# A change to a kernel

A Trainium2 kernel in Tile for eight cores. Each change is traced through the code before it is run; then its result is given, and at the end why.

## The inputs

From the reference program:

~~~python
kernel_name = 'mk_prb_d1_jaxref_r8_b21353'
~~~

The reference program's inputs, by name, type and shape, before any split over the cores:

~~~text
L0_attn_x: bfloat16 [1, 1024, 256]
L0_attn_Wqkv: bfloat16 [256, 768]
L0_attn_Wproj: bfloat16 [256, 256]
L0_attn_lambda_q1: bfloat16 [8]
L0_attn_lambda_k1: bfloat16 [8]
L0_attn_lambda_q2: bfloat16 [8]
L0_attn_lambda_k2: bfloat16 [8]
L0_ffn_w_gating: bfloat16 [2, 256, 1024]
L0_ffn_w_linear: bfloat16 [1024, 256]
~~~

## The kernel

This version passes the check below.

~~~python
import math
import concourse.bass as bass
from concourse import mybir
BF = mybir.dt.bfloat16
F32 = mybir.dt.float32
U16 = mybir.dt.uint16
U32 = mybir.dt.uint32
ACT = mybir.ActivationFunctionType
OP = mybir.AluOpType
AX = mybir.AxisListType
LAMBDA_INIT = 0.8 - 0.6 * math.exp(-0.3 * (2 - 1))
EPS = 1e-5
ALL8 = ("core_a", "core_b", "hbm")
C_GELU = math.sqrt(2.0 / math.pi)
TMIN = 2.0 ** -6
def input_shard_spec():
    return {
        "L0_attn_x": (None, ALL8, None),
        "L0_ffn_w_gating": (None, None, ALL8),
        "L0_ffn_w_linear": (ALL8, None),
    }
def kernel(tc, ins, outs):
    nc = tc.nc
    x = ins["L0_attn_x"]
    wqkv = ins["L0_attn_Wqkv"]
    wproj = ins["L0_attn_Wproj"]
    wg = ins["L0_ffn_w_gating"]
    wl = ins["L0_ffn_w_linear"]
    out = outs[0]
    with (
        tc.sbuf_pool(name="cst", bufs=1) as cp,
        tc.sbuf_pool(name="wrk", bufs=3) as wp,
        tc.psum_pool(name="ps", bufs=2) as pp,
    ):
        pid = nc.gpsimd.partition_id()
        x_sb = cp.tile([128, 256], BF, name="x_sb")
        nc.sync.dma_start(out=x_sb[:], in_=x[0])
        wcat = cp.tile([128, 768], BF, name="wcat")
        nc.sync.dma_start(
            out=wcat[:, 0:512].rearrange("p (g t f) -> p g t f", g=2, t=2),
            in_=wg.rearrange("g (t p) f -> p g t f", p=128),
        )
        nc.sync.dma_start(out=wcat[:, 512:768], in_=wl[:, :])
        wqkv_sb = cp.tile([128, 2, 768], BF, name="wqkv_sb")
        nc.scalar.dma_start(out=wqkv_sb[:], in_=wqkv.rearrange("(t p) f -> p t f", p=128))
        lam_sb = cp.tile([128, 4, 8], BF, name="lam_sb")
        for i, nm in enumerate(["L0_attn_lambda_q1", "L0_attn_lambda_q2", "L0_attn_lambda_k1", "L0_attn_lambda_k2"]):
            nc.sync.dma_start(out=lam_sb[:, i, :], in_=ins[nm][:].partition_broadcast(128))
        wproj_sb = cp.tile([128, 2, 256], BF, name="wproj_sb")
        nc.scalar.dma_start(out=wproj_sb[:], in_=wproj.rearrange("(t p) f -> p t f", p=128))
        ident = cp.tile([128, 128], BF, name="ident")
        nc.gpsimd.memset(ident[:], 0.0)
        nc.gpsimd.affine_select(out=ident[:], in_=ident[:], compare_op=OP.not_equal, fill=1.0,
                                base=0, pattern=[[-1, 128]], channel_multiplier=1)
        nhalf = cp.tile([128, 16], F32, name="nhalf")
        nc.gpsimd.memset(nhalf[:], -0.5)
        v_sb = cp.tile([128, 8, 2, 17], BF, name="v_sb")
        nc.vector.memset(v_sb[:], 1.0)
        wq_pad = cp.tile([128, 2, 4, 32], BF, name="wq_pad")
        wk_pad = cp.tile([128, 2, 4, 32], BF, name="wk_pad")
        nc.vector.memset(wq_pad[:], 0.0)
        nc.vector.memset(wk_pad[:], 0.0)
        wv = cp.tile([128, 2, 32], BF, name="wv")
        every_x = cp.tile([128, 8, 256], BF, name="every_x")
        wall = cp.tile([128, 8, 768], BF, name="wall")
        groups = [[0, 1, 2, 3], [4, 5, 6], [7]]
        steps = [1, 2, 3, 4, 4, 4, 4, 3, 3, 4, 4]
        dall = [cp.tile([128, len(g), 8, 32], BF, name=f"dall{i}") for i, g in enumerate(groups)]
        every_y = cp.tile([128, 8, 256], BF, name="every_y")
        SC = 1.0 / math.sqrt(8.0)
        KR = 1.0 / (1.0 - LAMBDA_INIT) ** 2
        with (
            tc.collective(
                replica_groups=[list(range(8))],
                shared_outs=[every_x[:], wall[:], every_y[:]] + [d[:] for d in dall],
                sems=3 + len(groups),
            ) as cc,
            tc.manual_schedule(),
        ):
            sems = cc.sems
            V = nc.vector
            st = cp.tile([128, 6], F32, name="st")
            V.bn_stats(out=st[:], in_=x_sb[:])
            mv = cp.tile([128, 2], F32, name="mv")
            V.bn_aggr(out=mv[:], in_=st[:])
            ve = cp.tile([128, 1], F32, name="ve")
            V.tensor_scalar(out=ve[:], in0=mv[:, 1:2], scalar1=EPS, scalar2=None, op0=OP.add)
            rstd = cp.tile([128, 1], F32, name="rstd")
            nc.gpsimd.tensor_tensor(out=rstd[:], in0=ve[:], in1=nhalf[:, 0:1], op=OP.pow)
            xnb = cp.tile([128, 256], BF, name="xnb")
            V.tensor_scalar(out=xnb[:], in0=x_sb[:], scalar1=mv[:, 0:1], scalar2=rstd[:],
                            op0=OP.subtract, op1=OP.mult)
            pt = pp.tile([128, 2, 128], BF, name="pt", tag="A", bufs=1)
            for t in range(2):
                nc.tensor.transpose(out=pt[:, t, :], in_=xnb[:, t * 128:(t + 1) * 128], identity=ident[:])
            xn = cp.tile([128, 256], F32, name="xn")
            V.tensor_scalar(out=xn[:], in0=x_sb[:], scalar1=mv[:, 0:1], scalar2=rstd[:],
                            op0=OP.subtract, op1=OP.mult)
            xnT = cp.tile([128, 256], BF, name="xnT")
            V.tensor_copy(out=xnT[:], in_=pt[:].rearrange("p a b -> p (a b)"))
            cc.remote_dma_broadcast_einops(every_x[:], xnT[:], remote_sem=sems[0], repeat="R p f -> S p R f")
            for dst, base in ((wq_pad, 0), (wk_pad, 128)):
                for t in range(2):
                    nc.gpsimd.tensor_copy(
                        out=dst[:, :, 2 * t:2 * t + 2, 0:8],
                        in_=wqkv_sb[:, :, bass.ds(pid * 16 + (base + 256 * t), 16)].rearrange("p k (h d) -> p k h d", h=2),
                    )
            nc.gpsimd.tensor_copy(out=wv[:], in_=wqkv_sb[:, :, bass.ds(pid * 32 + 512, 32)])
            wqe = cp.tile([128, 768], U16, name="wqe")
            wqm = cp.tile([128, 768], BF, name="wqm")
            wqs = cp.tile([128, 768], BF, name="wqs")
            wq8 = cp.tile([128, 768], BF, name="wq8")
            xe = cp.tile([128, 256], U32, name="xe")
            xm = cp.tile([128, 256], F32, name="xm")
            xs = cp.tile([128, 256], BF, name="xs")
            xq = cp.tile([128, 256], BF, name="xq")
            lp = cp.tile([128, 2, 8], F32, name="lp")
            ls = cp.tile([128, 2], F32, name="ls")
            le = cp.tile([128, 2], F32, name="le")
            nlam = cp.tile([128, 1], F32, name="nlam")
            V.tensor_scalar(out=wqe[:], in0=wcat[:].bitcast(U16), scalar1=0x7F80, scalar2=None, op0=OP.bitwise_and)
            V.tensor_scalar(out=xe[:], in0=xn[:].bitcast(U32), scalar1=0x7F800000, scalar2=None, op0=OP.bitwise_and)
            V.tensor_scalar(out=wqm[:], in0=wqe[:].bitcast(BF), scalar1=TMIN, scalar2=24.0, op0=OP.max, op1=OP.mult)
            V.tensor_scalar(out=xm[:], in0=xe[:].bitcast(F32), scalar1=TMIN, scalar2=24.0, op0=OP.max, op1=OP.mult)
            V.tensor_tensor(out=wqs[:], in0=wcat[:], in1=wqm[:], op=OP.add)
            V.tensor_tensor(out=xs[:], in0=xn[:], in1=xm[:], op=OP.add)
            V.tensor_tensor(out=wq8[:], in0=wqs[:], in1=wqm[:], op=OP.subtract)
            cc.remote_dma_broadcast_einops(wall[:], wq8[:], remote_sem=sems[1], repeat="R p f -> S p R f")
            V.tensor_tensor(out=xq[:], in0=xs[:], in1=xm[:], op=OP.subtract)
            V.tensor_tensor(out=lp[:], in0=lam_sb[:, 0:2, :], in1=lam_sb[:, 2:4, :], op=OP.mult)
            pt2 = pp.tile([128, 2, 128], BF, name="pt2", tag="A", bufs=1)
            for t in range(2):
                nc.tensor.transpose(out=pt2[:, t, :], in_=xq[:, t * 128:(t + 1) * 128], identity=ident[:])
            V.reduce_sum(out=ls[:], in_=lp[:], axis=AX.X)
            nc.scalar.activation(out=le[:], in_=ls[:], func=ACT.Exp)
            xqT = cp.tile([128, 2, 128], BF, name="xqT")
            V.tensor_copy(out=xqT[:], in_=pt2[:])
            V.tensor_tensor(out=nlam[:], in0=le[:, 1:2], in1=le[:, 0:1], op=OP.subtract)
            V.tensor_scalar(out=nlam[:], in0=nlam[:], scalar1=-LAMBDA_INIT, scalar2=None, op0=OP.add)
            cc.wait_inc(sems[0], 16, acquire=[every_x[:]])
            qT = cp.tile([128, 1024], BF, name="qT")
            kT = cp.tile([128, 1024], BF, name="kT")
            ex = every_x[:].rearrange("p r (t f) -> p r t f", t=2)
            def qk_proj(r0, r1, on_act):
                n = (r1 - r0) * 128
                ps = pp.tile([128, 2, 256], F32, name="ps", tag="B", bufs=1)
                for qk, w in enumerate((wq_pad, wk_pad)):
                    for t in range(2):
                        nc.tensor.matmul(ps[:, qk, 0:n], lhsT=w[:, t].rearrange("p a b -> p (a b)"),
                                         rhs=ex[:, r0:r1, t, :], start=(t == 0), stop=(t == 1))
                if on_act:
                    nc.scalar.copy(out=qT[:, r0 * 128:r1 * 128], in_=ps[:, 0, 0:n])
                else:
                    V.tensor_copy(out=qT[:, r0 * 128:r1 * 128], in_=ps[:, 0, 0:n])
                V.tensor_copy(out=kT[:, r0 * 128:r1 * 128], in_=ps[:, 1, 0:n])
            def v_proj():
                pv = pp.tile([128, 8, 32], F32, name="pv", tag="A", bufs=1)
                for r in range(8):
                    for t in range(2):
                        nc.tensor.matmul(pv[:, r, :], lhsT=ex[:, r, t, :], rhs=wv[:, t, :],
                                         start=(t == 0), stop=(t == 1))
                V.tensor_copy(out=v_sb[:, :, :, 0:16], in_=pv[:].rearrange("p r (h d) -> p r h d", h=2))
            blocks = [(i, j) for i in range(8) for j in [i] + list(range(i))]
            cuts = [0]
            for n in steps:
                cuts.append(cuts[-1] + n)
            assert cuts[-1] == len(blocks)
            acc = {}
            first = {}
            prs = {}
            gof = {i: gi for gi, g in enumerate(groups) for i in g}
            def scores(k):
                blk = blocks[cuts[k]:cuts[k + 1]]
                sus = [pp.tile([128, 2, 4, 128], F32, name="su", tag="S", bufs=3) for _ in range(2)]
                for bi, (i, j) in enumerate(blk):
                    for p in range(2):
                        for h in range(2):
                            r = 32 * (2 * p + h)
                            nc.tensor.matmul(sus[p][:, h, bi, :], lhsT=kT[r:r + 8, j * 128:(j + 1) * 128],
                                             rhs=qT[r:r + 8, i * 128:(i + 1) * 128], start=True, stop=True)
                prs[k] = []
                for p in range(2):
                    nb = len(blk)
                    pr = wp.tile([128, 2, 4, 128], BF, name="pr", tag="pr", bufs=6)
                    nc.scalar.activation(out=pr[:, :, 0:nb, :], in_=sus[p][:, :, 0:nb, :], func=ACT.Exp, scale=SC)
                    for bi, (i, j) in enumerate(blk):
                        if i == j:
                            nc.gpsimd.affine_select(out=pr[:, :, bi, :], in_=pr[:, :, bi, :], compare_op=OP.is_ge,
                                                    fill=0.0, base=0, pattern=[[0, 2], [1, 128]], channel_multiplier=-1)
                    prs[k].append(pr)
            def values(k, p):
                blk = blocks[cuts[k]:cuts[k + 1]]
                for bi, (i, j) in enumerate(blk):
                    gi = gof[i]
                    if gi not in acc:
                        acc[gi] = pp.tile([128, 28, 17], F32, name="acc", tag="A", bufs=1)
                    for h in range(2):
                        m = (i - groups[gi][0]) * 4 + 2 * p + h
                        nc.tensor.matmul(acc[gi][:, m, :], lhsT=prs[k][p][:, h, bi, :], rhs=v_sb[:, j, h, :],
                                         start=(gi not in first), stop=(j == max(i - 1, 0)), skip_group_check=True)
                        first[gi] = True
            def normalise(gi):
                g = groups[gi]
                n = len(g)
                a = acc[gi]
                rec = wp.tile([128, n * 4], F32, name="rec", tag="rec", bufs=2)
                V.reciprocal(out=rec[:], in_=a[:, 0:n * 4, 16])
                A = wp.tile([128, n * 4, 16], F32, name="A", tag="A", bufs=2)
                V.tensor_tensor(out=A[:], in0=a[:, 0:n * 4, 0:16],
                                in1=rec[:].unsqueeze(2).to_broadcast([128, n * 4, 16]), op=OP.mult)
                Av = A[:].rearrange("p (n t h) d -> p n t (h d)", n=n, t=2)
                df = wp.tile([128, n * 2, 16], F32, name="df", tag="df", bufs=2)
                V.scalar_tensor_tensor(out=df[:].rearrange("p (n h) d -> p n (h d)", n=n), in0=Av[:, :, 1, :],
                                       scalar=nlam[:], in1=Av[:, :, 0, :], op0=OP.mult, op1=OP.add)
                sq = wp.tile([128, n * 2, 16], F32, name="sq", tag="sq", bufs=2)
                V.tensor_tensor(out=sq[:], in0=df[:], in1=df[:], op=OP.mult)
                ss = wp.tile([128, n * 2], F32, name="ss", tag="ss", bufs=2)
                V.reduce_sum(out=ss[:], in_=sq[:], axis=AX.X)
                V.tensor_scalar(out=ss[:], in0=ss[:], scalar1=KR / 16.0, scalar2=KR * EPS, op0=OP.mult, op1=OP.add)
                rr = wp.tile([128, n * 2], F32, name="rr", tag="rr", bufs=2)
                nc.gpsimd.tensor_tensor(out=rr[:], in0=ss[:], in1=nhalf[:, 0:n * 2], op=OP.pow)
                return df, rr
            def send(gi, df, rr):
                n = len(groups[gi])
                dn = wp.tile([128, n * 32], BF, name="dn", tag=f"dn{gi}", bufs=1)
                V.tensor_tensor(out=dn[:].rearrange("p (m d) -> p m d", d=16), in0=df[:],
                                in1=rr[:].unsqueeze(2).to_broadcast([128, n * 2, 16]), op=OP.mult)
                cc.remote_dma_broadcast_einops(dall[gi][:], dn[:].rearrange("p (n f) -> p n f", n=n), remote_sem=sems[3 + gi],
                                               repeat="R p n f -> S p n R f")
            gu = cp.tile([128, 2, 8, 128], BF, name="gu")
            act = cp.tile([128, 1024], BF, name="act")
            actq = cp.tile([128, 1024], BF, name="actq")
            s1 = cp.tile([128, 1024], F32, name="s1")
            s2 = cp.tile([128, 1024], F32, name="s2")
            th = cp.tile([128, 1024], F32, name="th")
            ge = cp.tile([128, 1024], BF, name="ge")
            ae = cp.tile([128, 1024], U16, name="ae")
            am = cp.tile([128, 1024], BF, name="am")
            asm = cp.tile([128, 1024], BF, name="asm")
            def ffn_up(c):
                pg = pp.tile([128, 2, 2, 128], F32, name="pg", tag="B", bufs=1)
                for hh in range(2):
                    for g in range(2):
                        for t in range(2):
                            nc.tensor.matmul(pg[:, g, hh, :],
                                             lhsT=wall[:, 2 * c + hh, (g * 2 + t) * 128:(g * 2 + t + 1) * 128],
                                             rhs=xqT[:, t, :], start=(t == 0), stop=(t == 1))
                V.tensor_copy(out=gu[:, :, 2 * c:2 * c + 2, :], in_=pg[:])
            def ffn_gelu_a(f):
                sl = slice(f * 512, (f + 1) * 512)
                gg = gu[:, 0].rearrange("p a b -> p (a b)")[:, sl]
                V.tensor_tensor(out=s1[:, sl], in0=gg, in1=gg, op=OP.mult)
                V.tensor_scalar(out=s1[:, sl], in0=s1[:, sl], scalar1=0.044715, scalar2=1.0, op0=OP.mult, op1=OP.add)
                V.tensor_tensor(out=s2[:, sl], in0=s1[:, sl], in1=gg, op=OP.mult)
                nc.scalar.activation(out=th[:, sl], in_=s2[:, sl], func=ACT.Tanh, scale=C_GELU)
            def ffn_gelu_b(f):
                sl = slice(f * 512, (f + 1) * 512)
                gg = gu[:, 0].rearrange("p a b -> p (a b)")[:, sl]
                uu = gu[:, 1].rearrange("p a b -> p (a b)")[:, sl]
                V.scalar_tensor_tensor(out=ge[:, sl], in0=th[:, sl], scalar=1.0, in1=gg, op0=OP.add, op1=OP.mult)
                V.scalar_tensor_tensor(out=act[:, sl], in0=ge[:, sl], scalar=0.5, in1=uu, op0=OP.mult, op1=OP.mult)
                V.tensor_scalar(out=ae[:, sl], in0=act[:, sl].bitcast(U16), scalar1=0x7F80, scalar2=None, op0=OP.bitwise_and)
                V.tensor_scalar(out=am[:, sl], in0=ae[:, sl].bitcast(BF), scalar1=TMIN, scalar2=24.0, op0=OP.max, op1=OP.mult)
                V.tensor_tensor(out=asm[:, sl], in0=act[:, sl], in1=am[:, sl], op=OP.add)
                V.tensor_tensor(out=actq[:, sl], in0=asm[:, sl], in1=am[:, sl], op=OP.subtract)
            def ffn_down():
                po = pp.tile([128, 256], F32, name="po", tag="B", bufs=1)
                for k in range(8):
                    nc.tensor.matmul(po[:], lhsT=actq[:, k * 128:(k + 1) * 128], rhs=wall[:, k, 512:768],
                                     start=(k == 0), stop=(k == 7))
                ff = cp.tile([128, 256], BF, name="ff")
                V.tensor_copy(out=ff[:], in_=po[:])
                yy = cp.tile([128, 256], BF, name="yy")
                V.tensor_tensor(out=yy[:], in0=ff[:], in1=x_sb[:], op=OP.add)
                cc.remote_dma_broadcast_einops(every_y[:], yy[:], remote_sem=sems[2], repeat="R p f -> S p R f")
            def project(gi, ii, tag):
                i = groups[gi][ii]
                bufs = 3 if tag == "S" else 1
                pd = pp.tile([128, 2, 128], BF, name="pd", tag=tag, bufs=bufs)
                for t in range(2):
                    nc.tensor.transpose(out=pd[:, t, :], in_=dall[gi][:, ii, 4 * t:4 * t + 4, :].rearrange("p a b -> p (a b)"),
                                        identity=ident[:])
                dT = wp.tile([128, 2, 128], BF, name="dT", tag="dT", bufs=2)
                V.tensor_copy(out=dT[:], in_=pd[:])
                pf = pp.tile([128, 256], F32, name="pf", tag=tag, bufs=bufs)
                for t in range(2):
                    nc.tensor.matmul(pf[:], lhsT=dT[:, t, :], rhs=wproj_sb[:, t, :], start=(t == 0), stop=(t == 1))
                fo = wp.tile([128, 256], BF, name="fo", tag="fo", bufs=3)
                V.tensor_tensor(out=fo[:], in0=pf[:], in1=every_y[:, i, :], op=OP.add)
                nc.sync.dma_start(out=out[0, i * 128:(i + 1) * 128, :], in_=fo[:])
            qk_proj(0, 1, True)
            scores(0)
            qk_proj(1, 2, True)
            scores(1)
            v_proj()
            qk_proj(2, 4, False)
            scores(2)
            values(0, 0)
            values(0, 1)
            qk_proj(4, 6, False)
            values(1, 0)
            scores(3)
            values(1, 1)
            qk_proj(6, 8, False)
            values(2, 0)
            cc.wait_inc(sems[1], 16, acquire=[wall[:]])
            scores(4)
            values(2, 1)
            values(3, 0)
            ffn_up(0)
            scores(5)
            values(3, 1)
            d0 = normalise(0)
            values(4, 0)
            ffn_up(1)
            scores(6)
            send(0, *d0)
            values(4, 1)
            values(5, 0)
            ffn_gelu_a(0)
            ffn_up(2)
            scores(7)
            ffn_gelu_b(0)
            values(5, 1)
            values(6, 0)
            ffn_up(3)
            scores(8)
            ffn_gelu_a(1)
            values(6, 1)
            values(7, 0)
            scores(9)
            ffn_gelu_b(1)
            values(7, 1)
            values(8, 0)
            values(8, 1)
            d1 = normalise(1)
            ffn_down()
            scores(10)
            values(9, 0)
            values(9, 1)
            send(1, *d1)
            values(10, 0)
            values(10, 1)
            cc.wait_inc(sems[2], 16, acquire=[every_y[:]])
            cc.wait_inc(sems[3], 16, acquire=[dall[0][:]])
            d2 = normalise(2)
            for ii in range(4):
                project(0, ii, "S")
            send(2, *d2)
            cc.wait_inc(sems[4], 16, acquire=[dall[1][:]])
            for ii in range(3):
                project(1, ii, "S")
            cc.wait_inc(sems[5], 16, acquire=[dall[2][:]])
            project(2, 0, "S")
~~~

## The check

Each version is built for the chip and then run in the instruction-level simulator with its race detector on. The run must end, and the outputs must be finite and agree with the reference within bounds. A version can fail by a data race, a semaphore race, a deadlock, NaN or inf, wrong values, a read of memory that it has not written, or a refusal by the build. The simulator fills memory that was never written with NaN and refuses most reads of bytes that still belong to an earlier tile. Tile gives a tile its slot at its first write; tiles of one tag take their slots in the order in which the code first writes them, while other ready work may be reordered; a deadlock over slots is found when the kernel is built.

## Change 1, to the kernel above

~~~diff
--- before.py
+++ after.py
@@ -13,6 +13,8 @@
 ALL8 = ("core_a", "core_b", "hbm")
 C_GELU = math.sqrt(2.0 / math.pi)
 TMIN = 2.0 ** -6
+SC = 1.0 / math.sqrt(8.0)
+KR = 1.0 / (1.0 - LAMBDA_INIT) ** 2
 def input_shard_spec():
     return {
         "L0_attn_x": (None, ALL8, None),
@@ -32,84 +34,101 @@
         tc.sbuf_pool(name="wrk", bufs=3) as wp,
         tc.psum_pool(name="ps", bufs=2) as pp,
     ):
-        pid = nc.gpsimd.partition_id()
+        V = nc.vector
+        G = nc.gpsimd
         x_sb = cp.tile([128, 256], BF, name="x_sb")
         nc.sync.dma_start(out=x_sb[:], in_=x[0])
+        wqkv_sb = cp.tile([128, 2, 768], BF, name="wqkv_sb")
+        wqkv_v = wqkv.rearrange("(t p) f -> p t f", p=128)
+        nc.scalar.dma_start(out=wqkv_sb[:, :, 0:512], in_=wqkv_v[:, :, 0:512])
+        nc.sync.dma_start(out=wqkv_sb[:, :, 512:768], in_=wqkv_v[:, :, 512:768])
         wcat = cp.tile([128, 768], BF, name="wcat")
         nc.sync.dma_start(
             out=wcat[:, 0:512].rearrange("p (g t f) -> p g t f", g=2, t=2),
             in_=wg.rearrange("g (t p) f -> p g t f", p=128),
         )
         nc.sync.dma_start(out=wcat[:, 512:768], in_=wl[:, :])
-        wqkv_sb = cp.tile([128, 2, 768], BF, name="wqkv_sb")
-        nc.scalar.dma_start(out=wqkv_sb[:], in_=wqkv.rearrange("(t p) f -> p t f", p=128))
         lam_sb = cp.tile([128, 4, 8], BF, name="lam_sb")
         for i, nm in enumerate(["L0_attn_lambda_q1", "L0_attn_lambda_q2", "L0_attn_lambda_k1", "L0_attn_lambda_k2"]):
             nc.sync.dma_start(out=lam_sb[:, i, :], in_=ins[nm][:].partition_broadcast(128))
         wproj_sb = cp.tile([128, 2, 256], BF, name="wproj_sb")
-        nc.scalar.dma_start(out=wproj_sb[:], in_=wproj.rearrange("(t p) f -> p t f", p=128))
+        nc.sync.dma_start(out=wproj_sb[:], in_=wproj.rearrange("(t p) f -> p t f", p=128))
         ident = cp.tile([128, 128], BF, name="ident")
-        nc.gpsimd.memset(ident[:], 0.0)
-        nc.gpsimd.affine_select(out=ident[:], in_=ident[:], compare_op=OP.not_equal, fill=1.0,
-                                base=0, pattern=[[-1, 128]], channel_multiplier=1)
+        G.memset(ident[:], 0.0)
+        G.affine_select(out=ident[:], in_=ident[:], compare_op=OP.not_equal, fill=1.0,
+                        base=0, pattern=[[-1, 128]], channel_multiplier=1)
         nhalf = cp.tile([128, 16], F32, name="nhalf")
-        nc.gpsimd.memset(nhalf[:], -0.5)
+        G.memset(nhalf[:], -0.5)
         v_sb = cp.tile([128, 8, 2, 17], BF, name="v_sb")
-        nc.vector.memset(v_sb[:], 1.0)
-        wq_pad = cp.tile([128, 2, 4, 32], BF, name="wq_pad")
-        wk_pad = cp.tile([128, 2, 4, 32], BF, name="wk_pad")
-        nc.vector.memset(wq_pad[:], 0.0)
-        nc.vector.memset(wk_pad[:], 0.0)
-        wv = cp.tile([128, 2, 32], BF, name="wv")
-        every_x = cp.tile([128, 8, 256], BF, name="every_x")
+        V.memset(v_sb[:], 1.0)
+        epsln = cp.tile([128, 1], F32, name="epsln")
+        V.memset(epsln[:], EPS)
+        epsr = cp.tile([128, 1], F32, name="epsr")
+        V.memset(epsr[:], KR * EPS)
+        qkT = cp.tile([128, 2, 1024], BF, name="qkT")
         wall = cp.tile([128, 8, 768], BF, name="wall")
+        every_y = cp.tile([128, 8, 256], BF, name="every_y")
         groups = [[0, 1, 2, 3], [4, 5, 6], [7]]
-        steps = [1, 2, 3, 4, 4, 4, 4, 3, 3, 4, 4]
-        dall = [cp.tile([128, len(g), 8, 32], BF, name=f"dall{i}") for i, g in enumerate(groups)]
-        every_y = cp.tile([128, 8, 256], BF, name="every_y")
-        SC = 1.0 / math.sqrt(8.0)
-        KR = 1.0 / (1.0 - LAMBDA_INIT) ** 2
+        steps = [2, 4, 4, 4, 4, 4, 4, 2, 3, 3, 2]
+        dall = [cp.tile([128, len(g) * 2, 128], BF, name=f"dall{i}") for i, g in enumerate(groups)]
         with (
             tc.collective(
                 replica_groups=[list(range(8))],
-                shared_outs=[every_x[:], wall[:], every_y[:]] + [d[:] for d in dall],
-                sems=3 + len(groups),
+                shared_outs=[qkT[:], v_sb[:], wall[:], every_y[:]] + [d[:] for d in dall],
+                sems=4 + len(groups),
             ) as cc,
             tc.manual_schedule(),
         ):
-            sems = cc.sems
-            V = nc.vector
+            sqk, sv, sw, sy = cc.sems[0:4]
+            sd = cc.sems[4:]
             st = cp.tile([128, 6], F32, name="st")
             V.bn_stats(out=st[:], in_=x_sb[:])
             mv = cp.tile([128, 2], F32, name="mv")
             V.bn_aggr(out=mv[:], in_=st[:])
-            ve = cp.tile([128, 1], F32, name="ve")
-            V.tensor_scalar(out=ve[:], in0=mv[:, 1:2], scalar1=EPS, scalar2=None, op0=OP.add)
+            std = cp.tile([128, 1], F32, name="std")
+            nc.scalar.activation(out=std[:], in_=mv[:, 1:2], func=ACT.Sqrt, bias=epsln[:])
             rstd = cp.tile([128, 1], F32, name="rstd")
-            nc.gpsimd.tensor_tensor(out=rstd[:], in0=ve[:], in1=nhalf[:, 0:1], op=OP.pow)
+            V.reciprocal(out=rstd[:], in_=std[:])
             xnb = cp.tile([128, 256], BF, name="xnb")
             V.tensor_scalar(out=xnb[:], in0=x_sb[:], scalar1=mv[:, 0:1], scalar2=rstd[:],
                             op0=OP.subtract, op1=OP.mult)
-            pt = pp.tile([128, 2, 128], BF, name="pt", tag="A", bufs=1)
+            pt = pp.tile([128, 2, 128], BF, name="pt", tag="B", bufs=1)
             for t in range(2):
                 nc.tensor.transpose(out=pt[:, t, :], in_=xnb[:, t * 128:(t + 1) * 128], identity=ident[:])
+            xnT = cp.tile([128, 2, 128], BF, name="xnT")
+            V.tensor_copy(out=xnT[:], in_=pt[:])
+            qks = cp.tile([128, 4, 128], BF, name="qks")
+            pqs = []
+            for t in range(2):
+                pq = pp.tile([128, 2, 128], F32, name="pq", tag="S", bufs=3)
+                for k in range(2):
+                    for c in range(2):
+                        f0 = (2 * t + k) * 128
+                        nc.tensor.matmul(pq[:, k, :], lhsT=wqkv_sb[:, c, f0:f0 + 128], rhs=xnT[:, c, :],
+                                         start=(c == 0), stop=(c == 1))
+                pqs.append(pq)
+            pvv = pp.tile([128, 256], F32, name="pvv", tag="S", bufs=3)
+            for c in range(2):
+                nc.tensor.matmul(pvv[:], lhsT=xnT[:, c, :], rhs=wqkv_sb[:, c, 512:768], start=(c == 0), stop=(c == 1))
+            vs = cp.tile([128, 256], BF, name="vs")
+            nc.scalar.copy(out=qks[:, 0:2, :], in_=pqs[0][:])
+            nc.scalar.copy(out=vs[:], in_=pvv[:])
             xn = cp.tile([128, 256], F32, name="xn")
             V.tensor_scalar(out=xn[:], in0=x_sb[:], scalar1=mv[:, 0:1], scalar2=rstd[:],
                             op0=OP.subtract, op1=OP.mult)
-            xnT = cp.tile([128, 256], BF, name="xnT")
-            V.tensor_copy(out=xnT[:], in_=pt[:].rearrange("p a b -> p (a b)"))
-            cc.remote_dma_broadcast_einops(every_x[:], xnT[:], remote_sem=sems[0], repeat="R p f -> S p R f")
-            for dst, base in ((wq_pad, 0), (wk_pad, 128)):
-                for t in range(2):
-                    nc.gpsimd.tensor_copy(
-                        out=dst[:, :, 2 * t:2 * t + 2, 0:8],
-                        in_=wqkv_sb[:, :, bass.ds(pid * 16 + (base + 256 * t), 16)].rearrange("p k (h d) -> p k h d", h=2),
-                    )
-            nc.gpsimd.tensor_copy(out=wv[:], in_=wqkv_sb[:, :, bass.ds(pid * 32 + 512, 32)])
             wqe = cp.tile([128, 768], U16, name="wqe")
             wqm = cp.tile([128, 768], BF, name="wqm")
             wqs = cp.tile([128, 768], BF, name="wqs")
             wq8 = cp.tile([128, 768], BF, name="wq8")
+            V.tensor_scalar(out=wqe[:], in0=wcat[:].bitcast(U16), scalar1=0x7F80, scalar2=None, op0=OP.bitwise_and)
+            V.tensor_copy(out=qks[:, 2:4, :], in_=pqs[1][:])
+            for t in range(2):
+                for h in range(2):
+                    m = 2 * t + h
+                    cc.remote_dma_broadcast_einops(qkT[32 * m:32 * m + 8], qks[64 * h:64 * h + 64, 2 * t:2 * t + 2, :],
+                                                   remote_sem=sqk, rearrange="R (S d) k b -> S d k (R b)")
+            cc.remote_dma_broadcast_einops(v_sb[:, :, :, 0:16], vs[:].rearrange("p (h s d) -> p h s d", h=2, s=8),
+                                           remote_sem=sv, rearrange="R p h S d -> S p R h d")
             xe = cp.tile([128, 256], U32, name="xe")
             xm = cp.tile([128, 256], F32, name="xm")
             xs = cp.tile([128, 256], BF, name="xs")
@@ -118,57 +137,34 @@
             ls = cp.tile([128, 2], F32, name="ls")
             le = cp.tile([128, 2], F32, name="le")
             nlam = cp.tile([128, 1], F32, name="nlam")
-            V.tensor_scalar(out=wqe[:], in0=wcat[:].bitcast(U16), scalar1=0x7F80, scalar2=None, op0=OP.bitwise_and)
-            V.tensor_scalar(out=xe[:], in0=xn[:].bitcast(U32), scalar1=0x7F800000, scalar2=None, op0=OP.bitwise_and)
+            V.tensor_tensor(out=lp[:], in0=lam_sb[:, 0:2, :], in1=lam_sb[:, 2:4, :], op=OP.mult)
             V.tensor_scalar(out=wqm[:], in0=wqe[:].bitcast(BF), scalar1=TMIN, scalar2=24.0, op0=OP.max, op1=OP.mult)
-            V.tensor_scalar(out=xm[:], in0=xe[:].bitcast(F32), scalar1=TMIN, scalar2=24.0, op0=OP.max, op1=OP.mult)
-            V.tensor_tensor(out=wqs[:], in0=wcat[:], in1=wqm[:], op=OP.add)
-            V.tensor_tensor(out=xs[:], in0=xn[:], in1=xm[:], op=OP.add)
-            V.tensor_tensor(out=wq8[:], in0=wqs[:], in1=wqm[:], op=OP.subtract)
-            cc.remote_dma_broadcast_einops(wall[:], wq8[:], remote_sem=sems[1], repeat="R p f -> S p R f")
-            V.tensor_tensor(out=xq[:], in0=xs[:], in1=xm[:], op=OP.subtract)
-            V.tensor_tensor(out=lp[:], in0=lam_sb[:, 0:2, :], in1=lam_sb[:, 2:4, :], op=OP.mult)
-            pt2 = pp.tile([128, 2, 128], BF, name="pt2", tag="A", bufs=1)
-            for t in range(2):
-                nc.tensor.transpose(out=pt2[:, t, :], in_=xq[:, t * 128:(t + 1) * 128], identity=ident[:])
             V.reduce_sum(out=ls[:], in_=lp[:], axis=AX.X)
             nc.scalar.activation(out=le[:], in_=ls[:], func=ACT.Exp)
+            V.tensor_tensor(out=wqs[:], in0=wcat[:], in1=wqm[:], op=OP.add)
+            V.tensor_scalar(out=xe[:], in0=xn[:].bitcast(U32), scalar1=0x7F800000, scalar2=None, op0=OP.bitwise_and)
+            V.tensor_tensor(out=wq8[:], in0=wqs[:], in1=wqm[:], op=OP.subtract)
+            cc.remote_dma_broadcast_einops(wall[:], wq8[:], remote_sem=sw, repeat="R p f -> S p R f")
+            V.tensor_scalar(out=xm[:], in0=xe[:].bitcast(F32), scalar1=TMIN, scalar2=24.0, op0=OP.max, op1=OP.mult)
+            V.tensor_tensor(out=nlam[:], in0=le[:, 1:2], in1=le[:, 0:1], op=OP.subtract)
+            V.tensor_tensor(out=xs[:], in0=xn[:], in1=xm[:], op=OP.add)
+            V.tensor_scalar(out=nlam[:], in0=nlam[:], scalar1=-LAMBDA_INIT, scalar2=None, op0=OP.add)
+            V.tensor_tensor(out=xq[:], in0=xs[:], in1=xm[:], op=OP.subtract)
             xqT = cp.tile([128, 2, 128], BF, name="xqT")
-            V.tensor_copy(out=xqT[:], in_=pt2[:])
-            V.tensor_tensor(out=nlam[:], in0=le[:, 1:2], in1=le[:, 0:1], op=OP.subtract)
-            V.tensor_scalar(out=nlam[:], in0=nlam[:], scalar1=-LAMBDA_INIT, scalar2=None, op0=OP.add)
-            cc.wait_inc(sems[0], 16, acquire=[every_x[:]])
-            qT = cp.tile([128, 1024], BF, name="qT")
-            kT = cp.tile([128, 1024], BF, name="kT")
-            ex = every_x[:].rearrange("p r (t f) -> p r t f", t=2)
-            def qk_proj(r0, r1, on_act):
-                n = (r1 - r0) * 128
-                ps = pp.tile([128, 2, 256], F32, name="ps", tag="B", bufs=1)
-                for qk, w in enumerate((wq_pad, wk_pad)):
-                    for t in range(2):
-                        nc.tensor.matmul(ps[:, qk, 0:n], lhsT=w[:, t].rearrange("p a b -> p (a b)"),
-                                         rhs=ex[:, r0:r1, t, :], start=(t == 0), stop=(t == 1))
-                if on_act:
-                    nc.scalar.copy(out=qT[:, r0 * 128:r1 * 128], in_=ps[:, 0, 0:n])
-                else:
-                    V.tensor_copy(out=qT[:, r0 * 128:r1 * 128], in_=ps[:, 0, 0:n])
-                V.tensor_copy(out=kT[:, r0 * 128:r1 * 128], in_=ps[:, 1, 0:n])
-            def v_proj():
-                pv = pp.tile([128, 8, 32], F32, name="pv", tag="A", bufs=1)
-                for r in range(8):
-                    for t in range(2):
-                        nc.tensor.matmul(pv[:, r, :], lhsT=ex[:, r, t, :], rhs=wv[:, t, :],
-                                         start=(t == 0), stop=(t == 1))
-                V.tensor_copy(out=v_sb[:, :, :, 0:16], in_=pv[:].rearrange("p r (h d) -> p r h d", h=2))
+            cc.wait_inc(sqk, 64, acquire=[qkT[:]])
             blocks = [(i, j) for i in range(8) for j in [i] + list(range(i))]
             cuts = [0]
             for n in steps:
                 cuts.append(cuts[-1] + n)
             assert cuts[-1] == len(blocks)
-            acc = {}
+            acc_t = {}
             first = {}
             prs = {}
-            gof = {i: gi for gi, g in enumerate(groups) for i in g}
+            def acc_slot(i):
+                key = 1 if i == 7 else 0
+                if key not in acc_t:
+                    acc_t[key] = pp.tile([128, 4 if key else 28, 17], F32, name=f"acc{key}", tag="A", bufs=1)
+                return key, (0 if key else i * 4)
             def scores(k):
                 blk = blocks[cuts[k]:cuts[k + 1]]
                 sus = [pp.tile([128, 2, 4, 128], F32, name="su", tag="S", bufs=3) for _ in range(2)]
@@ -176,8 +172,8 @@
                     for p in range(2):
                         for h in range(2):
                             r = 32 * (2 * p + h)
-                            nc.tensor.matmul(sus[p][:, h, bi, :], lhsT=kT[r:r + 8, j * 128:(j + 1) * 128],
-                                             rhs=qT[r:r + 8, i * 128:(i + 1) * 128], start=True, stop=True)
+                            nc.tensor.matmul(sus[p][:, h, bi, :], lhsT=qkT[r:r + 8, 1, j * 128:(j + 1) * 128],
+                                             rhs=qkT[r:r + 8, 0, i * 128:(i + 1) * 128], start=True, stop=True)
                 prs[k] = []
                 for p in range(2):
                     nb = len(blk)
@@ -185,28 +181,26 @@
                     nc.scalar.activation(out=pr[:, :, 0:nb, :], in_=sus[p][:, :, 0:nb, :], func=ACT.Exp, scale=SC)
                     for bi, (i, j) in enumerate(blk):
                         if i == j:
-                            nc.gpsimd.affine_select(out=pr[:, :, bi, :], in_=pr[:, :, bi, :], compare_op=OP.is_ge,
-                                                    fill=0.0, base=0, pattern=[[0, 2], [1, 128]], channel_multiplier=-1)
+                            G.affine_select(out=pr[:, :, bi, :], in_=pr[:, :, bi, :], compare_op=OP.is_ge,
+                                            fill=0.0, base=0, pattern=[[0, 2], [1, 128]], channel_multiplier=-1)
                     prs[k].append(pr)
             def values(k, p):
                 blk = blocks[cuts[k]:cuts[k + 1]]
                 for bi, (i, j) in enumerate(blk):
-                    gi = gof[i]
-                    if gi not in acc:
-                        acc[gi] = pp.tile([128, 28, 17], F32, name="acc", tag="A", bufs=1)
+                    key, m0 = acc_slot(i)
                     for h in range(2):
-                        m = (i - groups[gi][0]) * 4 + 2 * p + h
-                        nc.tensor.matmul(acc[gi][:, m, :], lhsT=prs[k][p][:, h, bi, :], rhs=v_sb[:, j, h, :],
-                                         start=(gi not in first), stop=(j == max(i - 1, 0)), skip_group_check=True)
-                        first[gi] = True
-            def normalise(gi):
+                        nc.tensor.matmul(acc_t[key][:, m0 + 2 * p + h, :], lhsT=prs[k][p][:, h, bi, :], rhs=v_sb[:, j, h, :],
+                                         start=(key not in first), stop=(j == max(i - 1, 0)), skip_group_check=True)
+                        first[key] = True
+            def normalise(gi, tail):
                 g = groups[gi]
                 n = len(g)
-                a = acc[gi]
+                key, m0 = acc_slot(g[0])
+                a = acc_t[key][:, m0:m0 + 4 * n, :]
                 rec = wp.tile([128, n * 4], F32, name="rec", tag="rec", bufs=2)
-                V.reciprocal(out=rec[:], in_=a[:, 0:n * 4, 16])
+                V.reciprocal(out=rec[:], in_=a[:, :, 16])
                 A = wp.tile([128, n * 4, 16], F32, name="A", tag="A", bufs=2)
-                V.tensor_tensor(out=A[:], in0=a[:, 0:n * 4, 0:16],
+                V.tensor_tensor(out=A[:], in0=a[:, :, 0:16],
                                 in1=rec[:].unsqueeze(2).to_broadcast([128, n * 4, 16]), op=OP.mult)
                 Av = A[:].rearrange("p (n t h) d -> p n t (h d)", n=n, t=2)
                 df = wp.tile([128, n * 2, 16], F32, name="df", tag="df", bufs=2)
@@ -216,17 +210,25 @@
                 V.tensor_tensor(out=sq[:], in0=df[:], in1=df[:], op=OP.mult)
                 ss = wp.tile([128, n * 2], F32, name="ss", tag="ss", bufs=2)
                 V.reduce_sum(out=ss[:], in_=sq[:], axis=AX.X)
-                V.tensor_scalar(out=ss[:], in0=ss[:], scalar1=KR / 16.0, scalar2=KR * EPS, op0=OP.mult, op1=OP.add)
                 rr = wp.tile([128, n * 2], F32, name="rr", tag="rr", bufs=2)
-                nc.gpsimd.tensor_tensor(out=rr[:], in0=ss[:], in1=nhalf[:, 0:n * 2], op=OP.pow)
+                if tail:
+                    rq = wp.tile([128, n * 2], F32, name="rq", tag="rq", bufs=2)
+                    nc.scalar.activation(out=rq[:], in_=ss[:], func=ACT.Sqrt, scale=KR / 16.0, bias=epsr[:])
+                    V.reciprocal(out=rr[:], in_=rq[:])
+                else:
+                    V.tensor_scalar(out=ss[:], in0=ss[:], scalar1=KR / 16.0, scalar2=KR * EPS, op0=OP.mult, op1=OP.add)
+                    G.tensor_tensor(out=rr[:], in0=ss[:], in1=nhalf[:, 0:n * 2], op=OP.pow)
                 return df, rr
             def send(gi, df, rr):
                 n = len(groups[gi])
                 dn = wp.tile([128, n * 32], BF, name="dn", tag=f"dn{gi}", bufs=1)
                 V.tensor_tensor(out=dn[:].rearrange("p (m d) -> p m d", d=16), in0=df[:],
                                 in1=rr[:].unsqueeze(2).to_broadcast([128, n * 2, 16]), op=OP.mult)
-                cc.remote_dma_broadcast_einops(dall[gi][:], dn[:].rearrange("p (n f) -> p n f", n=n), remote_sem=sems[3 + gi],
-                                               repeat="R p n f -> S p n R f")
+                pd = pp.tile([n * 32, 128], BF, name="pd", tag="B", bufs=1)
+                nc.tensor.transpose(out=pd[:], in_=dn[:], identity=ident[:])
+                dT = wp.tile([n * 32, 128], BF, name="dT", tag=f"dT{gi}", bufs=1)
+                V.tensor_copy(out=dT[:], in_=pd[:])
+                cc.remote_dma_broadcast_einops(dall[gi][:], dT[:], remote_sem=sd[gi], repeat="R (m d) b -> S (R d) m b", sizes={"d": 16})
             gu = cp.tile([128, 2, 8, 128], BF, name="gu")
             act = cp.tile([128, 1024], BF, name="act")
             actq = cp.tile([128, 1024], BF, name="actq")
@@ -237,6 +239,8 @@
             ae = cp.tile([128, 1024], U16, name="ae")
             am = cp.tile([128, 1024], BF, name="am")
             asm = cp.tile([128, 1024], BF, name="asm")
+            gg = gu[:, 0].rearrange("p a b -> p (a b)")
+            uu = gu[:, 1].rearrange("p a b -> p (a b)")
             def ffn_up(c):
                 pg = pp.tile([128, 2, 2, 128], F32, name="pg", tag="B", bufs=1)
                 for hh in range(2):
@@ -248,17 +252,14 @@
                 V.tensor_copy(out=gu[:, :, 2 * c:2 * c + 2, :], in_=pg[:])
             def ffn_gelu_a(f):
                 sl = slice(f * 512, (f + 1) * 512)
-                gg = gu[:, 0].rearrange("p a b -> p (a b)")[:, sl]
-                V.tensor_tensor(out=s1[:, sl], in0=gg, in1=gg, op=OP.mult)
+                G.tensor_tensor(out=s1[:, sl], in0=gg[:, sl], in1=gg[:, sl], op=OP.mult)
                 V.tensor_scalar(out=s1[:, sl], in0=s1[:, sl], scalar1=0.044715, scalar2=1.0, op0=OP.mult, op1=OP.add)
-                V.tensor_tensor(out=s2[:, sl], in0=s1[:, sl], in1=gg, op=OP.mult)
+                V.tensor_tensor(out=s2[:, sl], in0=s1[:, sl], in1=gg[:, sl], op=OP.mult)
                 nc.scalar.activation(out=th[:, sl], in_=s2[:, sl], func=ACT.Tanh, scale=C_GELU)
             def ffn_gelu_b(f):
                 sl = slice(f * 512, (f + 1) * 512)
-                gg = gu[:, 0].rearrange("p a b -> p (a b)")[:, sl]
-                uu = gu[:, 1].rearrange("p a b -> p (a b)")[:, sl]
-                V.scalar_tensor_tensor(out=ge[:, sl], in0=th[:, sl], scalar=1.0, in1=gg, op0=OP.add, op1=OP.mult)
-                V.scalar_tensor_tensor(out=act[:, sl], in0=ge[:, sl], scalar=0.5, in1=uu, op0=OP.mult, op1=OP.mult)
+                V.scalar_tensor_tensor(out=ge[:, sl], in0=th[:, sl], scalar=1.0, in1=gg[:, sl], op0=OP.add, op1=OP.mult)
+                V.scalar_tensor_tensor(out=act[:, sl], in0=ge[:, sl], scalar=0.5, in1=uu[:, sl], op0=OP.mult, op1=OP.mult)
                 V.tensor_scalar(out=ae[:, sl], in0=act[:, sl].bitcast(U16), scalar1=0x7F80, scalar2=None, op0=OP.bitwise_and)
                 V.tensor_scalar(out=am[:, sl], in0=ae[:, sl].bitcast(BF), scalar1=TMIN, scalar2=24.0, op0=OP.max, op1=OP.mult)
                 V.tensor_tensor(out=asm[:, sl], in0=act[:, sl], in1=am[:, sl], op=OP.add)
@@ -272,83 +273,77 @@
                 V.tensor_copy(out=ff[:], in_=po[:])
                 yy = cp.tile([128, 256], BF, name="yy")
                 V.tensor_tensor(out=yy[:], in0=ff[:], in1=x_sb[:], op=OP.add)
-                cc.remote_dma_broadcast_einops(every_y[:], yy[:], remote_sem=sems[2], repeat="R p f -> S p R f")
-            def project(gi, ii, tag):
+                cc.remote_dma_broadcast_einops(every_y[:], yy[:], remote_sem=sy, repeat="R p f -> S p R f")
+            def project(gi, ii):
                 i = groups[gi][ii]
-                bufs = 3 if tag == "S" else 1
-                pd = pp.tile([128, 2, 128], BF, name="pd", tag=tag, bufs=bufs)
-                for t in range(2):
-                    nc.tensor.transpose(out=pd[:, t, :], in_=dall[gi][:, ii, 4 * t:4 * t + 4, :].rearrange("p a b -> p (a b)"),
-                                        identity=ident[:])
-                dT = wp.tile([128, 2, 128], BF, name="dT", tag="dT", bufs=2)
-                V.tensor_copy(out=dT[:], in_=pd[:])
-                pf = pp.tile([128, 256], F32, name="pf", tag=tag, bufs=bufs)
-                for t in range(2):
-                    nc.tensor.matmul(pf[:], lhsT=dT[:, t, :], rhs=wproj_sb[:, t, :], start=(t == 0), stop=(t == 1))
-                fo = wp.tile([128, 256], BF, name="fo", tag="fo", bufs=3)
+                pf = pp.tile([128, 256], F32, name="pf", tag="S", bufs=3)
+                for h in range(2):
+                    nc.tensor.matmul(pf[:], lhsT=dall[gi][:, 2 * ii + h, :], rhs=wproj_sb[:, h, :], start=(h == 0), stop=(h == 1))
+                fo = wp.tile([128, 256], BF, name="fo", tag="fo", bufs=4)
                 V.tensor_tensor(out=fo[:], in0=pf[:], in1=every_y[:, i, :], op=OP.add)
                 nc.sync.dma_start(out=out[0, i * 128:(i + 1) * 128, :], in_=fo[:])
-            qk_proj(0, 1, True)
             scores(0)
-            qk_proj(1, 2, True)
+            pt2 = pp.tile([128, 2, 128], BF, name="pt2", tag="B", bufs=1)
+            for t in range(2):
+                nc.tensor.transpose(out=pt2[:, t, :], in_=xq[:, t * 128:(t + 1) * 128], identity=ident[:])
+            V.tensor_copy(out=xqT[:], in_=pt2[:])
             scores(1)
-            v_proj()
-            qk_proj(2, 4, False)
-            scores(2)
+            cc.wait_inc(sv, 16, acquire=[v_sb[:]])
             values(0, 0)
             values(0, 1)
-            qk_proj(4, 6, False)
+            scores(2)
             values(1, 0)
+            values(1, 1)
             scores(3)
-            values(1, 1)
-            qk_proj(6, 8, False)
+            cc.wait_inc(sw, 16, acquire=[wall[:]])
             values(2, 0)
-            cc.wait_inc(sems[1], 16, acquire=[wall[:]])
+            values(2, 1)
+            d0 = normalise(0, False)
+            ffn_up(0)
             scores(4)
-            values(2, 1)
             values(3, 0)
-            ffn_up(0)
+            values(3, 1)
+            ffn_up(1)
             scores(5)
-            values(3, 1)
-            d0 = normalise(0)
+            ffn_gelu_a(0)
             values(4, 0)
-            ffn_up(1)
+            values(4, 1)
+            ffn_up(2)
             scores(6)
             send(0, *d0)
-            values(4, 1)
+            ffn_gelu_b(0)
             values(5, 0)
-            ffn_gelu_a(0)
-            ffn_up(2)
+            values(5, 1)
+            ffn_up(3)
             scores(7)
-            ffn_gelu_b(0)
-            values(5, 1)
+            ffn_gelu_a(1)
             values(6, 0)
-            ffn_up(3)
+            values(6, 1)
             scores(8)
-            ffn_gelu_a(1)
-            values(6, 1)
+            ffn_gelu_b(1)
             values(7, 0)
+            values(7, 1)
+            d1 = normalise(1, False)
             scores(9)
-            ffn_gelu_b(1)
-            values(7, 1)
+            ffn_down()
             values(8, 0)
             values(8, 1)
-            d1 = normalise(1)
-            ffn_down()
             scores(10)
+            send(1, *d1)
             values(9, 0)
             values(9, 1)
-            send(1, *d1)
+            cc.wait_inc(sd[0], 16, acquire=[dall[0][:]])
+            cc.wait_inc(sy, 16, acquire=[every_y[:]])
             values(10, 0)
             values(10, 1)
-            cc.wait_inc(sems[2], 16, acquire=[every_y[:]])
-            cc.wait_inc(sems[3], 16, acquire=[dall[0][:]])
-            d2 = normalise(2)
-            for ii in range(4):
-                project(0, ii, "S")
+            d2 = normalise(2, True)
+            for ii in range(2):
+                project(0, ii)
             send(2, *d2)
-            cc.wait_inc(sems[4], 16, acquire=[dall[1][:]])
+            for ii in range(2, 4):
+                project(0, ii)
+            cc.wait_inc(sd[1], 16, acquire=[dall[1][:]])
             for ii in range(3):
-                project(1, ii, "S")
-            cc.wait_inc(sems[5], 16, acquire=[dall[2][:]])
-            project(2, 0, "S")
+                project(1, ii)
+            cc.wait_inc(sd[2], 16, acquire=[dall[2][:]])
+            project(2, 0)
~~~

### Trace

1. The diff in order.
- Constants: `SC` and `KR` move to module level, and the `pid` register goes.
- Loads: `wqkv_sb` is loaded by two DMAs (columns 0:512 and 512:768), and `wproj_sb` moves to `nc.sync`.
- Tiles: `wq_pad`, `wk_pad`, `wv`, `every_x`, `qT`, `kT` go. `qkT`, `epsln`, `epsr`, `qks`, `vs` come. `dall` becomes `[128, 2n, 128]`, and `steps` changes.
- Collective: `qkT` and `v_sb` join `shared_outs`; there are 7 semaphores.
- Prologue: `rstd` comes from Sqrt and reciprocal. Each core projects its own 128 tokens in tag S, then sends q, k by four broadcasts on `sqk` and v on `sv`.
- Attention: one `acc0` serves rows 0..6 and `acc1` row 7, tag A. `normalise` gains a Sqrt tail.
- `send` transposes in tag B before a broadcast. `project` loses its transpose.
- FFN: one multiply goes to `G`; `gg`, `uu` are hoisted. The schedule is reordered.

2. Constants, loads and removed names. `wqkv_v[:, :, 0:512]` and `512:768` together fill all 768 columns of both chunks. `pid` had users only in the removed copies. `nhalf` still feeds the pow in `normalise`. `epsln` and `epsr` are memset by V before any activation reads them. These close.

3. Head indexing. Formerly core S took columns 16S+8h+d, which is head 2S+h. Now `qks[64*h:64*h+64]` with `(S d)` gives column 64h+8S+d, head 8h+S. Does v agree? `"p (h s d)"` with h=2, s=8 gives column 128h+16s+d, also head 8h+s. The index k is 0 for q and 1 for k, because `f0 = (2 * t + k) * 128` gives q at 0 and 256, k at 128 and 384, the former bases. Closed: every head is still covered once, with q, k and v matched.

4. Local projection. `pq[:, k, :]` is [128 features, 128 tokens] from `lhsT=wqkv_sb[:, c, f0:f0+128]` and `xnT[:, c, :]`; chunk c is rows c*128+p on both sides. Does k=1's start damage k=0, sharing a bank? The Trainium skill's PSUM page says start clears bits and not data, and k=0 has finished both chunks by then, so nothing is lost. `pvv` is [tokens, 256]. All three use tag S and are evacuated by ScalarE or VectorE.

5. The q/k broadcast. For m=0..3, `qkT[32*m:32*m+8]` receives `d k (R b)`: 8 partitions, 2, 1024. Sender R writes columns 128R..128R+127. `scores` reads only `qkT[r:r+8, ...]` with r=32m, so the 24 unwritten partitions per quadrant are never read. Could the wait pass early? The old broadcast was matched by a wait of 16; four on `sqk` give 64, and `cc.wait_inc(sqk, 64, ...)` asks for the full total, so no subset of increments satisfies it.

6. `v_sb` as destination. `V.memset(v_sb[:], 1.0)` writes all 17 columns, and peers later write 0:16. Can a peer's write precede the memset? The memset is traced before the `tc.collective` that lists `v_sb[:]` in `shared_outs`, and a collective has ready signals for which peers wait. The printed lines do not show what a ready signal depends on, so this rests on the collective respecting earlier accesses of its shared outputs. Column 16 keeps its 1.0, since `v_sb[:, :, :, 0:16]` excludes it. `cc.wait_inc(sv, 16, ...)` precedes `values(0, 0)`.

7. Blocks. `steps` sums to 2+24+2+3+3+2=36. Cuts are 0,2,6,10,14,18,22,26,28,31,34,36. Rows 0..3 are blocks 0..9, finished by `values(2, 1)`, just before `normalise(0, False)`. Rows 4..6 are 10..27, finished by `values(7, 1)`, before `normalise(1, False)`. Row 7 starts at 28 in `values(8, 0)`. Every read follows its last accumulation.

8. `acc0` shared by two groups. It takes 28*17*4=1904 bytes, one bank. Only its first matmul has start true; later columns find bits clear, overwrite, then add. Row 6 uses columns 24..27, the last. Does `values(3, 0)` on PE collide with the VectorE reads of `normalise(0)`? They are the same tile and bank, and same-bank accesses of two engines are serialised by the bank tracker. `acc1` is first written after the last read of `acc0` in code order, so the single A slot frees without a cycle.

9. PSUM space and slots. S is 3 slots of 4096 bytes, 6 banks; A and B are one each: 8 banks. Tag B order is `pt`, `pt2`, `pg` three times, `pd`, `pg`, `po`, `pd`, `pd`. Each is evacuated by a V copy printed beside it. `send(0)` comes after `ffn_up(2)` and its copy, so no B tile waits on a later one. For tag `pr`, at most scores k and k+1 are live, 4 of 6.

10. `send` and `project`. `dn` is [128, 32n], columns (m d) with m=2ii+h. The transpose gives 128, 96 or 32 partitions, and `dT` matches. `"R (m d) b -> S (R d) m b"` puts feature 16R+d on partition and m in the free dim. `wproj_sb[:, h, :]` holds rows 128h+p, with p=16R+d, so head 8h+R meets its own rows. Is the access pattern legal? The source walks m in steps of 16 partitions while the destination keeps m in the free dim. The skill's DMA page warns that a non-leading dim stepping partitions mis-addresses. Whether the helper splits by m, with increments still totalling 16, is not printed. `sizes={"d": 16}` shows the factoring is an argument of that call. This is unresolved but shows no fault in the code.

11. `normalise` tail: sqrt(KR/16*ss + KR*EPS), then reciprocal, equals the pow form. In the LayerNorm, sqrt(var+EPS) then reciprocal equals the old pow too. The 4-bit rounding in `xq` could flip only for values at a rounding edge. The added `G.tensor_tensor` reads and writes SBUF only, so GpSimd may do it.

12. Waits across cores. All q, k, v and wall broadcasts precede the wait on `sqk`. `send(0)` precedes the wait on `sd[0]`, `ffn_down` the one on `sy`, `send(1)` the one on `sd[1]`, and `send(2)` the one on `sd[2]`. `pt2` needs `xq`, traced earlier. No cycle appears.

13. Weighing. No definite fault is found. The riskiest access is the `dT` broadcast that regroups partitions; next is the remote write over the memset `v_sb`, closed by listing `v_sb[:]` in `shared_outs` after the memset. The index algebra of both agrees with their readers, so a pass is the forecast, with a refusal or wrong addressing of that broadcast as the main residual.

Verdict before the run: it passes the check (chance of passing: 70 in 100).

### Result

The version passed the check.

## Why change 1 passed

A near version deadlocked:

~~~text
concourse.bass_interp.DeadlockException: Deadlock detected!
Tile po_659 (needed by I-660, InstMatmult from kernel.py::266) is waiting for a slot of tag 'B' of pool 'ps' (bufs=1); all of that tag's slots are held by acc1_619.
If the tiles on a line above must be live at the same time, raise bufs= for their tag or give some of them another tag.
Core 0, ins I-661, InstMatmult from kernel.py::266 deadlocked waiting for instruction I-660, InstMatmult from kernel.py::266 to start in instruction I-661
Core 0, ins I-662, InstMatmult from kernel.py::266 deadlocked waiting for instruction I-661, InstMatmult from kernel.py::266 to start in instruction I-662
[cut]
~~~

From that version to this one (the hunks that bear on the fault; 4 others are left out):

~~~diff
--- before.py
+++ after.py
@@ -70,5 +70,5 @@
         every_y = cp.tile([128, 8, 256], BF, name="every_y")
         groups = [[0, 1, 2, 3], [4, 5, 6], [7]]
-        steps = [2, 4, 4, 4, 4, 4, 4, 4, 4, 2]
+        steps = [2, 4, 4, 4, 4, 4, 4, 2, 3, 3, 2]
         dall = [cp.tile([128, len(g) * 2, 128], BF, name=f"dall{i}") for i, g in enumerate(groups)]
         with (
@@ -162,5 +164,5 @@
                 key = 1 if i == 7 else 0
                 if key not in acc_t:
-                    acc_t[key] = pp.tile([128, 4 if key else 28, 17], F32, name=f"acc{key}", tag="B" if key else "A", bufs=1)
+                    acc_t[key] = pp.tile([128, 4 if key else 28, 17], F32, name=f"acc{key}", tag="A", bufs=1)
                 return key, (0 if key else i * 4)
             def scores(k):
~~~

Every B and A slot is single (`bufs=1`), so the change could most easily have broken at `acc1`, row 7's accumulator.

In the near version `acc1` had tag B, and its `steps` put blocks 26 to 29 in one step. Row 7 starts at block 28, so `values(7, 0)` gave `acc1` the B slot before `ffn_down()` asked for `po`. `acc1` is released only after `normalise(2, True)`, which needs the later `values` matmuls; that those stand behind `po`'s matmuls on TensorE is inferred from the deadlock, since the near version's call order is not printed. The message names that pair: `po_659` waits for tag B, held by `acc1_619`.

Two lines prevent it.
- `tag="A"` takes `acc1` out of B.
- `steps` `[2, 4, 4, 4, 4, 4, 4, 2, 3, 3, 2]` has a cut at 28, so `values(7, 1)` ends row 6, `normalise(1, False)` makes the last read of `acc0`, and `values(8, 0)` only then first writes `acc1`.

With tag A and the old `steps`, `values(7, 0)` would want `acc1` while `acc0` still needed `values(7, 1)`: likely the same kind of deadlock, not run.

That a tile gets its slot at its first write is in the check's text; that the slot stays held while the tile still has readers to come is not stated there, but the message shows it: `acc1_619` still holds B when `po_659` asks. The near version got no program, so nothing reached a chip.

The trace in hindsight. Steps 7 to 9 decided it: the cut at 28, `acc1` written after `acc0`'s last read, and a tag B order in which each tile is evacuated before the next. Recounted, the cuts, 1904 bytes, the 8 banks, 4 of 6 `pr` slots and the total of 64 on `sqk` all hold.



Step 6 rested on what a ready signal depends on, and step 10 on how the helper splits the regrouped `dT` broadcast; neither is printed. The pass settles both for the simulator only. Step 9 did not ask what tag B would do with `acc1` in it, which is where the near version failed.

To carry over. When two accumulators share a one-slot PSUM tag, or one joins a one-slot tag that other tiles use, list the tag's first writes in code order and check that each earlier tile's last reader needs no matmul queued behind the next tile's first write. Recount where the step cuts fall, because a step that straddles two accumulators can break that order.
